# A change to a kernel

A Trainium2 kernel in Tile. Each change is traced through the code before it is run; then its result is given, and at the end why.

## The inputs

From the reference program:

~~~python
kernel_name = 'mk_adj_preln_d2_adj_512_4bbcff'
def setup_inputs(seed: int = 0):
    np.random.seed(seed)
    _w = jnp.asarray
    def _rec_inputs():
        import jax
        import jax.numpy as jnp
        _gk = jax.random.key(seed)
        x = -0.0003929 + 0.9999 * jax.random.normal(jax.random.fold_in(_gk, 1), (128, 128, 512), jnp.float32)
        _w = (1.0 + jnp.arange(128, dtype=jnp.float32)) ** -0.5
        _w = _w / _w.mean()
        _pij = jnp.clip(0.0625 * _w[:, None] * _w[None, :], 0.0, 1.0)
        _a = jax.random.uniform(jax.random.fold_in(_gk, 2), (128, 128)) < _pij
        _a = jnp.logical_or(_a, jnp.eye(128, dtype=bool))
        _af = _a.astype(jnp.float32)
        _af = _af * jax.random.uniform(jax.random.fold_in(_gk, 3), (128, 128), jnp.float32, 0.05, 1)
        adj = _af
        return x, adj
    x, adj = _rec_inputs()
    def _L0_gnn_setup():
        import jax, jax.numpy as jnp
        import numpy as np
        B, N, D, O = (8, 4096, 512, 512)
        key = jax.random.key(seed)
        k1, k2, k3, k4 = jax.random.split(key, 4)
        x = jax.random.normal(k1, (B, N, D), dtype=jnp.float32)
        adj = jax.random.uniform(k2, (N, N), dtype=jnp.float32)
        weight = jax.random.normal(k3, (D, O), dtype=jnp.float32) * 0.02
        bias = jax.random.normal(k4, (O,), dtype=jnp.float32) * 0.02
        return {'x': x, 'adj': adj, 'weight': weight, 'bias': bias}
    _L0_gnn_all = _L0_gnn_setup()
    _L0_gnn_in = {k: v for k, v in _L0_gnn_all.items() if k in ('weight', 'bias', )}
    del _L0_gnn_all
    def _L1_gnn_setup():
        import jax, jax.numpy as jnp
        import numpy as np
        B, N, D, H = (16, 1025, 512, 8)
        LN_EPS = 1e-05
        def _make_mask(key, n):
            n_proto = n - 1
            adj = jax.random.bernoulli(key, 0.03, (n_proto, n_proto)).astype(jnp.float32)
            adj = jnp.clip(adj + adj.T + jnp.eye(n_proto, dtype=jnp.float32), 0.0, 1.0)
            mask = jnp.zeros((n, n), dtype=jnp.float32)
            mask = mask.at[0, :].set(1.0).at[:, 0].set(1.0)
            mask = mask.at[1:, 1:].set(adj)
            return mask
        key = jax.random.key(seed)
        ks = jax.random.split(key, 7)
        s = 1.0 / np.sqrt(D)
        return {'x': jax.random.normal(ks[0], (B, N, D), dtype=jnp.float32), 'w_qkv': jax.random.uniform(ks[1], (D, 3 * D), dtype=jnp.float32, minval=-s, maxval=s), 'w_proj': jax.random.uniform(ks[2], (D, D), dtype=jnp.float32, minval=-s, maxval=s), 'b_proj': jnp.zeros((D,), dtype=jnp.float32), 'ln_gamma': jnp.ones((D,), dtype=jnp.float32), 'ln_beta': jnp.zeros((D,), dtype=jnp.float32), 'attn_mask': _make_mask(ks[3], N)}
    _L1_gnn_all = _L1_gnn_setup()
    _L1_gnn_in = {k: v for k, v in _L1_gnn_all.items() if k in ('w_qkv', 'w_proj', 'b_proj', 'ln_gamma', 'ln_beta', )}
    del _L1_gnn_all
    return {
        "x": x,
        "adj": adj,
        "L0_gnn_weight": _L0_gnn_in["weight"],
        "L0_gnn_bias": _L0_gnn_in["bias"],
        "L1_gnn_w_qkv": _L1_gnn_in["w_qkv"],
        "L1_gnn_w_proj": _L1_gnn_in["w_proj"],
        "L1_gnn_b_proj": _L1_gnn_in["b_proj"],
        "L1_gnn_ln_gamma": _L1_gnn_in["ln_gamma"],
        "L1_gnn_ln_beta": _L1_gnn_in["ln_beta"],
    }
~~~

## The kernel

This version passes the check below.

~~~python
import heapq
from contextlib import ExitStack
import concourse.bass as bass
import concourse.tile as tile
from concourse import mybir
from concourse.masks import make_identity
from concourse._compat import with_exitstack
F32 = mybir.dt.float32
AF = mybir.ActivationFunctionType
ALU = mybir.AluOpType
AX = mybir.AxisListType
P = 128
EPS = 1e-5
MASKED = 1e30
@with_exitstack
def kernel_body(
    ctx: ExitStack,
    tc: tile.TileContext,
    x: bass.AP,
    adj: bass.AP,
    w0: bass.AP,
    b0: bass.AP,
    w_qkv: bass.AP,
    w_proj: bass.AP,
    b_proj: bass.AP,
    gamma: bass.AP,
    beta: bass.AP,
    out: bass.AP,
):
    nc = tc.nc
    B, N, D = x.shape
    H = 8
    HD = D // H
    C = D // P
    G = 4
    Q, R = 4, 32
    assert N == P and HD * 2 == P and B % G == 0
    scale = HD ** -0.5
    const = ctx.enter_context(tc.tile_pool(name="const", bufs=1))
    work = ctx.enter_context(tc.tile_pool(name="work", bufs=2))
    stat = ctx.enter_context(tc.tile_pool(name="stat", bufs=4))
    dram = ctx.enter_context(tc.tile_pool(name="dram", bufs=3, space=bass.MemoryType.DRAM))
    psum = ctx.enter_context(tc.tile_pool(name="psum", bufs=2, space=bass.MemoryType.PSUM))
    ctx.enter_context(tc.manual_schedule())
    X, H0, YT, X1, X1D, H1, H1T, LEFT, QKT, V, S, PT, OT = ({} for _ in range(13))
    def mm_psum(name):
        return psum.tile([P, 512], F32, tag="mm", name=name)
    def load(i):
        X[i] = work.tile([P, D], F32, name="x", bufs=5)
        nc.sync.dma_start(out=X[i], in_=x[i])
    LOAD = 12
    for i in range(2):
        load(i)
    ident = const.tile([P, P], F32)
    make_identity(nc, ident)
    minus_half = const.tile([P, 1], F32)
    nc.vector.memset(minus_half, -0.5)
    adj_sb = const.tile([P, P], F32)
    nc.sync.dma_start(out=adj_sb, in_=adj)
    b0_b = const.tile([P, D], F32)
    nc.sync.dma_start(out=b0_b, in_=b0.partition_broadcast(P))
    w0_sb = const.tile([P, C, D], F32)
    nc.sync.dma_start(out=w0_sb, in_=w0.rearrange("(c p) o -> p c o", p=P))
    wqk_sb = const.tile([P, 7, 2, D], F32)
    wv_sb = const.tile([P, 7, 2, D // 2], F32)
    wp_sb = const.tile([P, C, D], F32)
    bp_b = const.tile([P, D], F32)
    gamma_b = const.tile([P, D], F32)
    beta_b = const.tile([P, D], F32)
    def load_layer1():
        for w, lo in ((wqk_sb, 0), (wv_sb, 2 * D)):
            n = w.shape[3]
            for k, row, col in ((0, 0, 0), (4, 0, 1), (5, 1, 0), (3, 1, 1)):
                nc.sync.dma_start(out=w[:, k], in_=w_qkv[row * 2 * P:(row + 1) * 2 * P, lo + col * n:lo + (col + 1) * n]
                                  .rearrange("(c p) o -> p c o", p=P))
        nc.sync.dma_start(out=wp_sb, in_=w_proj.rearrange("(c p) o -> p c o", p=P))
        for t, src in ((bp_b, b_proj), (gamma_b, gamma), (beta_b, beta)):
            nc.sync.dma_start(out=t, in_=src.partition_broadcast(P))
    def combine_weights():
        for w in (wqk_sb, wv_sb):
            nc.vector.tensor_tensor(w[:, 1], w[:, 4], w[:, 0], op=ALU.subtract)
            nc.vector.tensor_tensor(w[:, 2], w[:, 3], w[:, 1], op=ALU.subtract)
            nc.vector.tensor_tensor(w[:, 4], w[:, 3], w[:, 4], op=ALU.subtract)
            nc.vector.tensor_tensor(w[:, 6], w[:, 5], w[:, 2], op=ALU.subtract)
    adjT = const.tile([P, P], F32)
    pa = mm_psum("pa")
    nc.tensor.transpose(pa[:, :P], adj_sb, ident)
    nc.scalar.copy(adjT, pa[:, :P])
    maskb = const.tile([P, P], F32)
    edge = const.tile([P, P], F32)
    some = const.tile([P, 1], F32)
    nc.vector.tensor_scalar(edge, adj_sb, 0.0, None, op0=ALU.not_equal)
    nc.vector.tensor_reduce(some, edge, AX.X, ALU.max)
    nc.vector.reciprocal(some, some)
    nc.vector.tensor_scalar(some, some, 0.0, None, op0=ALU.mult)
    nc.vector.tensor_scalar(edge, edge, 1.0, MASKED, op0=ALU.subtract, op1=ALU.mult)
    nc.vector.tensor_scalar(maskb, edge, some, None, op0=ALU.add)
    def stats_of(src):
        st = stat.tile([P, nc.vector.BN_STATS_DIM], F32, name="st")
        nc.vector.bn_stats(st, src)
        mv = stat.tile([P, nc.vector.BN_AGGR_DIM], F32, name="mv")
        nc.vector.bn_aggr(mv, st)
        ve = stat.tile([P, 1], F32, name="ve")
        nc.vector.tensor_scalar(ve, mv[:, 1:2], EPS, None, op0=ALU.add)
        rs = stat.tile([P, 1], F32, name="rs")
        nc.gpsimd.tensor_tensor(rs, ve, minus_half, op=ALU.pow)
        return mv[:, 0:1], rs
    def exchange(t, dst, src):
        w = src.shape[2]
        d = dram.tile([P, Q, w], F32, name=f"d{w}")
        nc.sync.dma_start(out=d, in_=src)
        put(t + 3, exchange_back, dst, d)
    def exchange_back(dst, d):
        for q in range(Q):
            nc.sync.dma_start(out=dst[q * R:(q + 1) * R, :, :],
                              in_=d[:, q, :].rearrange("(n r) w -> r n w", n=Q))
    def relu_norm(dst, src, mean, rs):
        shift = stat.tile([P, 1], F32, name="shift")
        nc.vector.tensor_scalar(shift, mean, rs, -1.0, op0=ALU.mult, op1=ALU.mult)
        nc.scalar.activation(dst, src, AF.Relu, bias=shift, scale=rs)
    def norm0(i, t):
        x_ = X[i]
        h0 = H0[i] = work.tile([P, D], F32, name="h0", bufs=2)
        mv, rs = stats_of(x_)
        put(t + 3.5, relu_norm, h0, x_, mv, rs)
        put(t + 5, lambda: nc.gpsimd.tensor_tensor(x_, x_, b0_b, op=ALU.add))
    def mix(i, t):
        p = mm_psum("pmix")
        for c in range(C):
            nc.tensor.matmul(p[:, c * P:(c + 1) * P], lhsT=H0[i][:, c * P:(c + 1) * P], rhs=adjT,
                             start=True, stop=True)
        YT[i] = work.tile([P, C, P], F32, name="yT")
        put(t + 1, lambda: nc.scalar.copy(YT[i].rearrange("p c n -> p (c n)"), p))
        del H0[i]
    def layer0(i, t):
        p = mm_psum("pl0")
        for c in range(C):
            nc.tensor.matmul(p, lhsT=YT[i][:, c, :], rhs=w0_sb[:, c, :], start=(c == 0), stop=(c == C - 1))
        del YT[i]
        put(t + 3.7, norm1, i, t + 3.7, p)
    def norm1(i, t, p):
        X1[i] = work.tile([P, D], F32, name="x1", bufs=3)
        nc.vector.tensor_tensor(X1[i], p, X.pop(i), op=ALU.add)
        put(t + 3.5, norm1_out, i, t + 3.5, *stats_of(X1[i]))
    def norm1_out(i, t, mean, rs):
        h1 = work.tile([P, Q, C, R], F32, name="h1")
        relu_norm(h1.rearrange("p q c r -> p c q r"), X1[i].rearrange("p (c q r) -> p c q r", c=C, q=Q),
                  mean, rs)
        H1[i] = work.tile([P, Q, C * R], F32, name="h1x")
        exchange(t + 1.5, H1[i], h1.rearrange("p q c r -> p q (c r)"))
        nc.gpsimd.tensor_tensor(X1[i], X1[i], beta_b, op=ALU.add)
        X1D[i] = dram.tile([P, D], F32, name="x1d", bufs=14)
        nc.sync.dma_start(out=X1D[i], in_=X1.pop(i))
    def reload(i):
        X1[i] = work.tile([P, D], F32, name="x1b", bufs=2)
        nc.sync.dma_start(out=X1[i], in_=X1D.pop(i))
    def flip(i):
        g, j = divmod(i, G)
        if j == 0:
            H1T[g] = work.tile([P, C, G, P], F32, name="h1T")
        nc.vector.transpose(H1T[g][:, :, j, :].rearrange("p c (q r) -> p q c r", q=Q),
                            H1.pop(i).rearrange("p q (c r) -> p q c r", c=C))
    def left_factors(g):
        h = H1T[g]
        a11, a12, a21, a22 = (h[:, c:c + 2, b:b + 2, :] for b in (0, 2) for c in (0, 2))
        s1, s2, s3, s4 = (work.tile([P, 2, 2, P], F32, name=f"sum{k}", bufs=1) for k in range(4))
        nc.gpsimd.tensor_tensor(s1, a21, a22, op=ALU.add)
        nc.gpsimd.tensor_tensor(s2, s1, a11, op=ALU.subtract)
        nc.gpsimd.tensor_tensor(s4, a12, s2, op=ALU.subtract)
        nc.gpsimd.tensor_tensor(s3, a11, a21, op=ALU.subtract)
        LEFT[g] = (a11, s1, s2, s4, s3, a12, a22)
    def product(g, kind, k, p):
        left = LEFT[g][k]
        for half in range(2):
            for c in range(2):
                if kind == "v":
                    lhsT, rhs = left[:, c, half, :], wv_sb[:, k, c, :]
                else:
                    m = 2 * kind + half
                    lhsT, rhs = wqk_sb[:, k, c, m * P:(m + 1) * P], left[:, c].rearrange("p b n -> p (b n)")
                first = k in (0, 1, 5)
                nc.tensor.matmul(p[:, half, :], lhsT=lhsT, rhs=rhs, start=first and half == 0 and c == 0,
                                 stop=k in (3, 5, 6) and c == 1, skip_group_check=True)
    def chain(g):
        qa, qb = (work.tile([P, 2 * C, 2, P], F32, name="qkT", bufs=3) for _ in range(2))
        QKT[g] = (qa, qb)
        copy = nc.scalar.copy
        def add(c, p):
            nc.vector.tensor_tensor(c, p, c, op=ALU.add)
        for kind in (0, 1, "v"):
            if kind == "v":
                va, vb = (work.tile([P, 2, D], F32, name="v", bufs=3) for _ in range(2))
                V[g] = (va, vb)
                outs = [t[:, :, n * 2 * P:(n + 1) * 2 * P] for t in (va, vb) for n in range(2)]
            else:
                outs = [t[:, n * C + 2 * kind:n * C + 2 * kind + 2].rearrange("p m b n -> p m (b n)")
                        for t in (qa, qb) for n in range(2)]
            c11, c12, c21, c22 = outs
            banks = {}
            for k, (bank, f, c) in enumerate((("cx", copy, c11), ("cy", copy, c22), ("cx", copy, c12), ("cy", add, c12),
                                              ("cx", add, c22), ("cz", add, c11), ("cx", copy, c21))):
                t = yield
                if k in (0, 1, 5):
                    banks[bank] = psum.tile([P, 2, 2 * P], F32, tag=bank, name=bank, bufs=2 if bank == "cx" else 1)
                product(g, kind, k, banks[bank])
                put(t + 2, f, c, banks[bank])
    def scores(i, t):
        g, j = divmod(i, G)
        qk = QKT[g][j // 2]
        ps = [psum.tile([P, C, P], F32, tag="at", name=f"ps{e}") for e in range(2)]
        for c in range(C):
            for e in range(2):
                r = slice(e * HD, (e + 1) * HD)
                nc.tensor.matmul(ps[e][:, c, :], lhsT=qk[r, c, j % 2, :], rhs=qk[r, C + c, j % 2, :],
                                 start=True, stop=True)
        put(t + 1.2, softmax_mask, i, t + 1.2, ps)
    def softmax_mask(i, t, ps):
        s = work.tile([P, 2 * C, P], F32, name="s", bufs=1)
        m4 = maskb.unsqueeze(1).to_broadcast([P, C, P])
        for e in range(2):
            nc.vector.tensor_tensor(s[:, e * C:(e + 1) * C, :], ps[e], m4, op=ALU.add)
        mx = stat.tile([P, H], F32, name="mx")
        nc.vector.tensor_reduce(mx, s, AX.X, ALU.max)
        nc.vector.tensor_scalar(mx, mx, -scale, None, op0=ALU.mult)
        put(t + 3, softmax_exp, i, t + 3, s, mx)
    def softmax_exp(i, t, s, shift):
        e = work.tile([P, Q, H, R], F32, name="e", bufs=1)
        sm = stat.tile([P, H], F32, name="sm")
        def exps(heads):
            for h in heads:
                nc.scalar.activation(e[:, :, h, :], s[:, h, :].rearrange("p (q r) -> p q r", q=Q), AF.Exp,
                                     bias=shift[:, h:h + 1], scale=scale, accum_out=sm[:, h:h + 1])
        exps(range(H // 2))
        put(t + 2, exps, range(H // 2, H))
        put(t + 4.2, softmax_divide, i, t + 4.2, e, sm)
    def softmax_divide(i, t, e, sm):
        nc.vector.reciprocal(sm, sm)
        nc.gpsimd.tensor_tensor(e, e, sm.unsqueeze(1).unsqueeze(3).to_broadcast([P, Q, H, R]), op=ALU.mult)
        S[i] = work.tile([P, Q, H * R], F32, name="sx", bufs=1)
        exchange(t + 2, S[i], e.rearrange("p q h r -> p q (h r)"))
    def flip_probs(i):
        PT[i] = work.tile([P, 2 * C, P], F32, name="pT")
        nc.vector.transpose(PT[i].rearrange("p h (q r) -> p q h r", q=Q),
                            S.pop(i).rearrange("p q (h r) -> p q h r", h=H))
    def attend(i, t):
        v = V[i // G][i % G // 2][:, i % 2, :]
        p = mm_psum("po").rearrange("p (c n) -> p c n", c=C)
        for c in range(C):
            for e in range(2):
                h = (2 * c + e) * HD
                nc.tensor.matmul(p[e * HD:(e + 1) * HD, c, :], lhsT=v[:, h:h + HD],
                                 rhs=PT[i][:, e * C + c, :], start=True, stop=True)
        OT[i] = work.tile([P, C, P], F32, name="oT")
        put(t + 1.2, nc.scalar.copy, OT[i], p)
        del PT[i]
    def project(i, t):
        p = mm_psum("pp")
        for c in range(C):
            nc.tensor.matmul(p, lhsT=OT[i][:, c, :], rhs=wp_sb[:, c, :], start=(c == 0), stop=(c == C - 1))
        del OT[i]
        put(t + 3.7, finish, i, t + 3.7, p)
    def finish(i, t, p):
        o = work.tile([P, D], F32, name="o")
        nc.vector.tensor_tensor(o, p, bp_b, op=ALU.add)
        mean, rs = stats_of(o)
        t_ = work.tile([P, D], F32, name="t", bufs=2)
        nc.vector.scalar_tensor_tensor(t_, o, mean, gamma_b, op0=ALU.subtract, op1=ALU.mult)
        nc.gpsimd.tensor_tensor(o, o, X1.pop(i), op=ALU.add)
        put(t + 8, finish_out, i, t_, rs, o)
    def finish_out(i, t_, rs, o):
        nc.vector.scalar_tensor_tensor(t_, t_, rs, o, op0=ALU.mult, op1=ALU.add)
        nc.sync.dma_start(out=out[i], in_=t_)
    later = []
    def put(t, f, *a):
        heapq.heappush(later, (t, len(seq), f, a))
        seq.append(None)
    seq = []
    SLOT = 19.0
    def at(t, f, i, timed=True):
        if 0 <= i < B:
            put(t, f, i, *((t,) if timed else ()))
    def step(t, c):
        c.send(t)
    for i in range(-LOAD, B + 3):
        t = i * SLOT
        at(t, load, i + LOAD, False)
        if i == 2 - LOAD:
            put(t, load_layer1)
        at(t + 0.5, scores, i)
        at(t + 1, norm0, i + 10)
        at(t + 3, project, i - 2)
        at(t + 4, reload, i - 1, False)
        at(t + 8, mix, i + 9)
        at(t + 9, flip, i + 7, False)
        at(t + 11, layer0, i + 8)
        at(t + 11, flip_probs, i - 1, False)
        at(t + 15.8, attend, i - 1)
    def begin(g, t):
        c = chain(g)
        next(c)
        n = 0
        for j in range(G):
            for at_ in (1.5, 6.5, 9.2, 14.3, 17) + ((18,) if j == G - 1 else ()):
                put(t + j * SLOT + at_, steps, c, t + j * SLOT + at_)
    def steps(c, t):
        try:
            c.send(t)
        except StopIteration:
            pass
    put(-6 * SLOT, combine_weights)
    for g in range(B // G):
        t = ((g - 1) * G + 1) * SLOT
        put(t - 5, left_factors, g)
        put(t + 0.1, begin, g, t)
    while later:
        t, _, f, a = heapq.heappop(later)
        f(*a)
_INS = ["x", "adj", "L0_gnn_weight", "L0_gnn_bias", "L1_gnn_w_qkv", "L1_gnn_w_proj", "L1_gnn_b_proj",
        "L1_gnn_ln_gamma", "L1_gnn_ln_beta"]
_OUTS = [((128, 128, 512), "float32")]
def kernel(**inputs):
    import numpy as _np
    import concourse.bacc as _bacc
    import concourse.tile as _tile
    from concourse import mybir as _mybir
    from concourse.bass_utils import run_bass_kernel_spmd as _run
    nc = _bacc.Bacc("TRN2", target_bir_lowering=False, num_devices=1)
    arrays, args = {}, []
    for name in _INS:
        a = _np.ascontiguousarray(inputs[name])
        arrays[f"in_{name}_dram"] = a
        args.append(nc.dram_tensor(f"in_{name}_dram", a.shape, _mybir.dt.from_np(a.dtype), kind="ExternalInput").ap())
    for i, (shape, dtype) in enumerate(_OUTS):
        dt = _mybir.dt.from_np(_np.dtype(dtype))
        args.append(nc.dram_tensor(f"out_{i}_dram", shape, dt, kind="ExternalOutput").ap())
    with _tile.TileContext(nc) as tc:
        kernel_body(tc, *args)
    r = _run(nc, [arrays], core_ids=[0])
    got = tuple(r.results[0][f"out_{i}_dram"] for i in range(len(_OUTS)))
    return got[0]
~~~

## The check

Each version is built for the chip and then run in the instruction-level simulator with its race detector on. The run must end, and the outputs must be finite and agree with the reference within bounds. A version can fail by a data race, a semaphore race, a deadlock, NaN or inf, wrong values, a read of memory that it has not written, or a refusal by the build. The simulator fills memory that was never written with NaN and refuses most reads of bytes that still belong to an earlier tile. Tile gives a tile its slot at its first write; tiles of one tag take their slots in the order in which the code first writes them, while other ready work may be reordered; a deadlock over slots is found when the kernel is built.

## Change 1, to the kernel above

~~~diff
--- before.py
+++ after.py
@@ -34,67 +34,87 @@
     C = D // P
     G = 4
     Q, R = 4, 32
+    F = D // 2
     assert N == P and HD * 2 == P and B % G == 0
     scale = HD ** -0.5
     const = ctx.enter_context(tc.tile_pool(name="const", bufs=1))
     work = ctx.enter_context(tc.tile_pool(name="work", bufs=2))
-    stat = ctx.enter_context(tc.tile_pool(name="stat", bufs=4))
+    stat = ctx.enter_context(tc.tile_pool(name="stat", bufs=8))
     dram = ctx.enter_context(tc.tile_pool(name="dram", bufs=3, space=bass.MemoryType.DRAM))
-    psum = ctx.enter_context(tc.tile_pool(name="psum", bufs=2, space=bass.MemoryType.PSUM))
+    psum = ctx.enter_context(tc.tile_pool(name="psum", bufs=1, space=bass.MemoryType.PSUM))
     ctx.enter_context(tc.manual_schedule())
-    X, H0, YT, X1, X1D, H1, H1T, LEFT, QKT, V, S, PT, OT = ({} for _ in range(13))
-    def mm_psum(name):
-        return psum.tile([P, 512], F32, tag="mm", name=name)
+    X, H0, YT, X1, X1D, H1, H1T, WQ, QKT, V, S, PT, OT, O, X1B, LEFT0, LEFT1, LEFT2 = ({} for _ in range(18))
     def load(i):
-        X[i] = work.tile([P, D], F32, name="x", bufs=5)
+        X[i] = work.tile([P, D], F32, name="x", bufs=6)
         nc.sync.dma_start(out=X[i], in_=x[i])
-    LOAD = 12
     for i in range(2):
         load(i)
+    adj_sb = const.tile([P, P], F32)
+    nc.sync.dma_start(out=adj_sb, in_=adj)
+    w0_sb = const.tile([P, 7, 2, F], F32)
+    wp_sb = const.tile([P, 7, 2, F], F32)
+    b0_b = const.tile([P, D], F32)
+    bp_b = const.tile([P, D], F32)
+    gamma_b = const.tile([P, D], F32)
+    beta_b = const.tile([P, D], F32)
+    def block(w, row, col):
+        return w[row * F:(row + 1) * F, col:col + F].rearrange("(c p) o -> p c o", p=P)
+    def load_square(w_sb, w):
+        for k, row, col in ((0, 0, 0), (4, 0, F), (5, 1, 0), (3, 1, F)):
+            nc.sync.dma_start(out=w_sb[:, k], in_=block(w, row, col))
+    def broadcast(t, src):
+        nc.sync.dma_start(out=t, in_=src.partition_broadcast(P))
+    def combine(eng, b11, b12, b21, b22, t1, t2, t3, t4):
+        eng.tensor_tensor(t1, b12, b11, op=ALU.subtract)
+        eng.tensor_tensor(t2, b22, t1, op=ALU.subtract)
+        eng.tensor_tensor(t3, b22, b12, op=ALU.subtract)
+        eng.tensor_tensor(t4, b21, t2, op=ALU.subtract)
+    def combine_square(eng, w):
+        combine(eng, w[:, 0], w[:, 4], w[:, 5], w[:, 3], w[:, 1], w[:, 2], w[:, 4], w[:, 6])
+    load_square(w0_sb, w0)
+    for i in range(2, 4):
+        load(i)
+    broadcast(b0_b, b0)
+    KINDS = range(3)
+    def qkv_block(kind, row, col):
+        return block(w_qkv, row, 2 * D + col * F if kind == 2 else col * D + kind * F)
+    SUMS = {(kind, k): dram.tile([P, 2, F], F32, name=f"wt{kind}{k}", bufs=1) for kind in KINDS for k in (1, 2, 4, 6)}
+    def weight_tile(name, **kw):
+        return work.tile([P, 2, F], F32, name=name, **kw)
+    def combine_qkv(eng, kind):
+        b = []
+        for row, col in ((0, 0), (0, 1), (1, 0), (1, 1)):
+            t = weight_tile("wq", bufs=5)
+            nc.sync.dma_start(out=t, in_=qkv_block(kind, row, col))
+            b.append(t)
+        sums = [work.tile([P, D], F32, name=n, bufs=b_).rearrange("p (c o) -> p c o", c=2)
+                for n, b_ in (("o", 3), ("o", 3), ("t", 2), ("t", 2))]
+        combine(eng, *b, *sums)
+        for k, t in zip((1, 2, 4, 6), sums):
+            nc.sync.dma_start(out=SUMS[kind, k], in_=t)
+    def fetch(g, kind, k):
+        t = WQ[g, kind, k] = weight_tile("wq", bufs=5)
+        plain = {0: (0, 0), 3: (1, 1), 5: (1, 0)}
+        nc.sync.dma_start(out=t, in_=qkv_block(kind, *plain[k]) if k in plain else SUMS[kind, k])
     ident = const.tile([P, P], F32)
     make_identity(nc, ident)
     minus_half = const.tile([P, 1], F32)
     nc.vector.memset(minus_half, -0.5)
-    adj_sb = const.tile([P, P], F32)
-    nc.sync.dma_start(out=adj_sb, in_=adj)
-    b0_b = const.tile([P, D], F32)
-    nc.sync.dma_start(out=b0_b, in_=b0.partition_broadcast(P))
-    w0_sb = const.tile([P, C, D], F32)
-    nc.sync.dma_start(out=w0_sb, in_=w0.rearrange("(c p) o -> p c o", p=P))
-    wqk_sb = const.tile([P, 7, 2, D], F32)
-    wv_sb = const.tile([P, 7, 2, D // 2], F32)
-    wp_sb = const.tile([P, C, D], F32)
-    bp_b = const.tile([P, D], F32)
-    gamma_b = const.tile([P, D], F32)
-    beta_b = const.tile([P, D], F32)
-    def load_layer1():
-        for w, lo in ((wqk_sb, 0), (wv_sb, 2 * D)):
-            n = w.shape[3]
-            for k, row, col in ((0, 0, 0), (4, 0, 1), (5, 1, 0), (3, 1, 1)):
-                nc.sync.dma_start(out=w[:, k], in_=w_qkv[row * 2 * P:(row + 1) * 2 * P, lo + col * n:lo + (col + 1) * n]
-                                  .rearrange("(c p) o -> p c o", p=P))
-        nc.sync.dma_start(out=wp_sb, in_=w_proj.rearrange("(c p) o -> p c o", p=P))
-        for t, src in ((bp_b, b_proj), (gamma_b, gamma), (beta_b, beta)):
-            nc.sync.dma_start(out=t, in_=src.partition_broadcast(P))
-    def combine_weights():
-        for w in (wqk_sb, wv_sb):
-            nc.vector.tensor_tensor(w[:, 1], w[:, 4], w[:, 0], op=ALU.subtract)
-            nc.vector.tensor_tensor(w[:, 2], w[:, 3], w[:, 1], op=ALU.subtract)
-            nc.vector.tensor_tensor(w[:, 4], w[:, 3], w[:, 4], op=ALU.subtract)
-            nc.vector.tensor_tensor(w[:, 6], w[:, 5], w[:, 2], op=ALU.subtract)
     adjT = const.tile([P, P], F32)
-    pa = mm_psum("pa")
-    nc.tensor.transpose(pa[:, :P], adj_sb, ident)
-    nc.scalar.copy(adjT, pa[:, :P])
     maskb = const.tile([P, P], F32)
-    edge = const.tile([P, P], F32)
-    some = const.tile([P, 1], F32)
-    nc.vector.tensor_scalar(edge, adj_sb, 0.0, None, op0=ALU.not_equal)
-    nc.vector.tensor_reduce(some, edge, AX.X, ALU.max)
-    nc.vector.reciprocal(some, some)
-    nc.vector.tensor_scalar(some, some, 0.0, None, op0=ALU.mult)
-    nc.vector.tensor_scalar(edge, edge, 1.0, MASKED, op0=ALU.subtract, op1=ALU.mult)
-    nc.vector.tensor_scalar(maskb, edge, some, None, op0=ALU.add)
+    def turn_adj():
+        pa = psum.tile([P, P], F32, tag="at", name="pa", bufs=2)
+        nc.tensor.transpose(pa, adj_sb, ident)
+        nc.scalar.copy(adjT, pa)
+    def make_mask():
+        edge = const.tile([P, P], F32)
+        some = const.tile([P, 1], F32)
+        nc.vector.tensor_scalar(edge, adj_sb, 0.0, None, op0=ALU.not_equal)
+        nc.vector.tensor_reduce(some, edge, AX.X, ALU.max)
+        nc.vector.reciprocal(some, some)
+        nc.vector.tensor_scalar(some, some, 0.0, None, op0=ALU.mult)
+        nc.vector.tensor_scalar(edge, edge, 1.0, MASKED, op0=ALU.subtract, op1=ALU.mult)
+        nc.vector.tensor_scalar(maskb, edge, some, None, op0=ALU.add)
     def stats_of(src):
         st = stat.tile([P, nc.vector.BN_STATS_DIM], F32, name="st")
         nc.vector.bn_stats(st, src)
@@ -105,6 +125,10 @@
         rs = stat.tile([P, 1], F32, name="rs")
         nc.gpsimd.tensor_tensor(rs, ve, minus_half, op=ALU.pow)
         return mv[:, 0:1], rs
+    def relu_norm(dst, src, mean, rs):
+        shift = stat.tile([P, 1], F32, name="shift")
+        nc.vector.tensor_scalar(shift, mean, rs, -1.0, op0=ALU.mult, op1=ALU.mult)
+        nc.scalar.activation(dst, src, AF.Relu, bias=shift, scale=rs)
     def exchange(t, dst, src):
         w = src.shape[2]
         d = dram.tile([P, Q, w], F32, name=f"d{w}")
@@ -114,10 +138,30 @@
         for q in range(Q):
             nc.sync.dma_start(out=dst[q * R:(q + 1) * R, :, :],
                               in_=d[:, q, :].rearrange("(n r) w -> r n w", n=Q))
-    def relu_norm(dst, src, mean, rs):
-        shift = stat.tile([P, 1], F32, name="shift")
-        nc.vector.tensor_scalar(shift, mean, rs, -1.0, op0=ALU.mult, op1=ALU.mult)
-        nc.scalar.activation(dst, src, AF.Relu, bias=shift, scale=rs)
+    def left_factors(a11, a12, a21, a22, name):
+        s1, s2, s3, s4 = (work.tile(list(a11.shape), F32, name=f"{name}{k}", bufs=1) for k in range(4))
+        nc.gpsimd.tensor_tensor(s1, a21, a22, op=ALU.add)
+        nc.gpsimd.tensor_tensor(s2, s1, a11, op=ALU.subtract)
+        nc.gpsimd.tensor_tensor(s4, a12, s2, op=ALU.subtract)
+        nc.gpsimd.tensor_tensor(s3, a11, a21, op=ALU.subtract)
+        return a11, s1, s2, s4, s3, a12, a22
+    PLAN = (("x", "start", 0), ("y", "start", 3), ("x", "start", 1), ("y", "add", 1), ("x", "add", 3),
+            ("z", "add", 0), ("x", "start", 2))
+    def seven(tags, product, start, results, after):
+        banks = {}
+        for k, (b, how, n) in enumerate(PLAN):
+            t = yield
+            first = k in (0, 1, 5)
+            if first:
+                banks[b] = psum.tile([P, 2, F], F32, tag=tags[b], name=f"p{tags[b]}", bufs=2 if b == "z" else 1)
+            product(k, banks[b], first, k in (3, 5, 6))
+            if how == "start":
+                put(t + after, start, n, banks[b])
+            else:
+                put(t + after, add, results[n], banks[b])
+    def add(c, p):
+        nc.vector.tensor_tensor(c, p.rearrange("p a f -> p (a f)")[:, :c.shape[1]] if len(c.shape) == 2 else p, c,
+                                op=ALU.add)
     def norm0(i, t):
         x_ = X[i]
         h0 = H0[i] = work.tile([P, D], F32, name="h0", bufs=2)
@@ -125,22 +169,30 @@
         put(t + 3.5, relu_norm, h0, x_, mv, rs)
         put(t + 5, lambda: nc.gpsimd.tensor_tensor(x_, x_, b0_b, op=ALU.add))
     def mix(i, t):
-        p = mm_psum("pmix")
+        p = psum.tile([P, C, P], F32, tag="at", name="pmix", bufs=2)
         for c in range(C):
-            nc.tensor.matmul(p[:, c * P:(c + 1) * P], lhsT=H0[i][:, c * P:(c + 1) * P], rhs=adjT,
-                             start=True, stop=True)
-        YT[i] = work.tile([P, C, P], F32, name="yT")
-        put(t + 1, lambda: nc.scalar.copy(YT[i].rearrange("p c n -> p (c n)"), p))
+            nc.tensor.matmul(p[:, c, :], lhsT=H0[i][:, c * P:(c + 1) * P], rhs=adjT, start=True, stop=True)
         del H0[i]
-    def layer0(i, t):
-        p = mm_psum("pl0")
-        for c in range(C):
-            nc.tensor.matmul(p, lhsT=YT[i][:, c, :], rhs=w0_sb[:, c, :], start=(c == 0), stop=(c == C - 1))
-        del YT[i]
-        put(t + 3.7, norm1, i, t + 3.7, p)
-    def norm1(i, t, p):
-        X1[i] = work.tile([P, D], F32, name="x1", bufs=3)
-        nc.vector.tensor_tensor(X1[i], p, X.pop(i), op=ALU.add)
+        if i % 2 == 0:
+            YT[i // 2] = work.tile([P, C, 2, P], F32, name="yT")
+        put(t + 1, nc.scalar.copy, YT[i // 2][:, :, i % 2, :], p)
+    def pair_left(j, src, left, name):
+        y = src.pop(j)
+        left[j] = left_factors(y[:, 0:2, 0, :], y[:, 2:4, 0, :], y[:, 0:2, 1, :], y[:, 2:4, 1, :], name)
+    def pair_chain(left, w_sb, tiles, addend):
+        def product(k, p, first, last):
+            for c in range(2):
+                nc.tensor.matmul(p[:, 0, :], lhsT=left[k][:, c, :], rhs=w_sb[:, k, c, :], start=first and c == 0,
+                                 stop=last and c == 1, skip_group_check=True)
+        results = [t[:, n * F:(n + 1) * F] for t in tiles for n in range(2)]
+        def start(n, p):
+            nc.vector.tensor_tensor(results[n], p[:, 0, :], addend[n // 2][:, n % 2 * F:(n % 2 + 1) * F], op=ALU.add)
+        return seven({"x": "d0", "y": "d1", "z": "z"}, product, start, results, 1.0)
+    def layer0(j):
+        for b in (2 * j, 2 * j + 1):
+            X1[b] = work.tile([P, D], F32, name="x1", bufs=3)
+        return pair_chain(LEFT0.pop(j), w0_sb, (X1[2 * j], X1[2 * j + 1]), (X.pop(2 * j), X.pop(2 * j + 1)))
+    def norm1(i, t):
         put(t + 3.5, norm1_out, i, t + 3.5, *stats_of(X1[i]))
     def norm1_out(i, t, mean, rs):
         h1 = work.tile([P, Q, C, R], F32, name="h1")
@@ -149,65 +201,44 @@
         H1[i] = work.tile([P, Q, C * R], F32, name="h1x")
         exchange(t + 1.5, H1[i], h1.rearrange("p q c r -> p q (c r)"))
         nc.gpsimd.tensor_tensor(X1[i], X1[i], beta_b, op=ALU.add)
-        X1D[i] = dram.tile([P, D], F32, name="x1d", bufs=14)
+        X1D[i] = dram.tile([P, D], F32, name="x1d", bufs=16)
         nc.sync.dma_start(out=X1D[i], in_=X1.pop(i))
-    def reload(i):
-        X1[i] = work.tile([P, D], F32, name="x1b", bufs=2)
-        nc.sync.dma_start(out=X1[i], in_=X1D.pop(i))
     def flip(i):
         g, j = divmod(i, G)
         if j == 0:
             H1T[g] = work.tile([P, C, G, P], F32, name="h1T")
         nc.vector.transpose(H1T[g][:, :, j, :].rearrange("p c (q r) -> p q c r", q=Q),
                             H1.pop(i).rearrange("p q (c r) -> p q c r", c=C))
-    def left_factors(g):
-        h = H1T[g]
-        a11, a12, a21, a22 = (h[:, c:c + 2, b:b + 2, :] for b in (0, 2) for c in (0, 2))
-        s1, s2, s3, s4 = (work.tile([P, 2, 2, P], F32, name=f"sum{k}", bufs=1) for k in range(4))
-        nc.gpsimd.tensor_tensor(s1, a21, a22, op=ALU.add)
-        nc.gpsimd.tensor_tensor(s2, s1, a11, op=ALU.subtract)
-        nc.gpsimd.tensor_tensor(s4, a12, s2, op=ALU.subtract)
-        nc.gpsimd.tensor_tensor(s3, a11, a21, op=ALU.subtract)
-        LEFT[g] = (a11, s1, s2, s4, s3, a12, a22)
-    def product(g, kind, k, p):
-        left = LEFT[g][k]
-        for half in range(2):
-            for c in range(2):
-                if kind == "v":
-                    lhsT, rhs = left[:, c, half, :], wv_sb[:, k, c, :]
-                else:
-                    m = 2 * kind + half
-                    lhsT, rhs = wqk_sb[:, k, c, m * P:(m + 1) * P], left[:, c].rearrange("p b n -> p (b n)")
-                first = k in (0, 1, 5)
-                nc.tensor.matmul(p[:, half, :], lhsT=lhsT, rhs=rhs, start=first and half == 0 and c == 0,
-                                 stop=k in (3, 5, 6) and c == 1, skip_group_check=True)
-    def chain(g):
-        qa, qb = (work.tile([P, 2 * C, 2, P], F32, name="qkT", bufs=3) for _ in range(2))
-        QKT[g] = (qa, qb)
-        copy = nc.scalar.copy
-        def add(c, p):
-            nc.vector.tensor_tensor(c, p, c, op=ALU.add)
-        for kind in (0, 1, "v"):
-            if kind == "v":
-                va, vb = (work.tile([P, 2, D], F32, name="v", bufs=3) for _ in range(2))
-                V[g] = (va, vb)
-                outs = [t[:, :, n * 2 * P:(n + 1) * 2 * P] for t in (va, vb) for n in range(2)]
-            else:
-                outs = [t[:, n * C + 2 * kind:n * C + 2 * kind + 2].rearrange("p m b n -> p m (b n)")
-                        for t in (qa, qb) for n in range(2)]
-            c11, c12, c21, c22 = outs
-            banks = {}
-            for k, (bank, f, c) in enumerate((("cx", copy, c11), ("cy", copy, c22), ("cx", copy, c12), ("cy", add, c12),
-                                              ("cx", add, c22), ("cz", add, c11), ("cx", copy, c21))):
-                t = yield
-                if k in (0, 1, 5):
-                    banks[bank] = psum.tile([P, 2, 2 * P], F32, tag=bank, name=bank, bufs=2 if bank == "cx" else 1)
-                product(g, kind, k, banks[bank])
-                put(t + 2, f, c, banks[bank])
+    def group_left(g):
+        h = H1T.pop(g)
+        LEFT1[g] = left_factors(h[:, 0:2, 0:2, :], h[:, 2:4, 0:2, :], h[:, 0:2, 2:4, :], h[:, 2:4, 2:4, :], "hsum")
+    def qkv(g, kind):
+        if kind == 0:
+            QKT[g] = [work.tile([P, 2 * C, 2, P], F32, name="qkT", bufs=3) for _ in range(2)]
+        if kind == 2:
+            V[g] = [work.tile([P, 2, D], F32, name="v", bufs=3) for _ in range(2)]
+            results = [t[:, :, n * F:(n + 1) * F] for t in V[g] for n in range(2)]
+        else:
+            results = [t[:, n * C + 2 * kind:n * C + 2 * kind + 2].rearrange("p m b n -> p m (b n)")
+                       for t in QKT[g] for n in range(2)]
+        def product(k, p, first, last):
+            left, w = LEFT1[g][k], WQ.pop((g, kind, k))
+            for half in range(2):
+                for c in range(2):
+                    if kind == 2:
+                        lhsT, rhs = left[:, c, half, :], w[:, c, :]
+                    else:
+                        lhsT, rhs = w[:, c, half * P:(half + 1) * P], left[:, c].rearrange("p b n -> p (b n)")
+                    nc.tensor.matmul(p[:, half, :], lhsT=lhsT, rhs=rhs, start=first and half == 0 and c == 0,
+                                     stop=last and c == 1, skip_group_check=True)
+        def start(n, p):
+            nc.scalar.copy(results[n], p)
+        odd = (3 * g + kind) % 2
+        return seven({"x": f"c{odd}", "y": f"c{1 - odd}", "z": "z"}, product, start, results, 1.9)
     def scores(i, t):
         g, j = divmod(i, G)
         qk = QKT[g][j // 2]
-        ps = [psum.tile([P, C, P], F32, tag="at", name=f"ps{e}") for e in range(2)]
+        ps = [psum.tile([P, C, P], F32, tag="at", name=f"ps{e}", bufs=2) for e in range(2)]
         for c in range(C):
             for e in range(2):
                 r = slice(e * HD, (e + 1) * HD)
@@ -239,79 +270,110 @@
         S[i] = work.tile([P, Q, H * R], F32, name="sx", bufs=1)
         exchange(t + 2, S[i], e.rearrange("p q h r -> p q (h r)"))
     def flip_probs(i):
-        PT[i] = work.tile([P, 2 * C, P], F32, name="pT")
+        PT[i] = work.tile([P, 2 * C, P], F32, name="pT", bufs=1)
         nc.vector.transpose(PT[i].rearrange("p h (q r) -> p q h r", q=Q),
                             S.pop(i).rearrange("p q (h r) -> p q h r", h=H))
     def attend(i, t):
         v = V[i // G][i % G // 2][:, i % 2, :]
-        p = mm_psum("po").rearrange("p (c n) -> p c n", c=C)
+        p = psum.tile([P, C, P], F32, tag="at", name="po", bufs=2)
         for c in range(C):
             for e in range(2):
                 h = (2 * c + e) * HD
                 nc.tensor.matmul(p[e * HD:(e + 1) * HD, c, :], lhsT=v[:, h:h + HD],
                                  rhs=PT[i][:, e * C + c, :], start=True, stop=True)
-        OT[i] = work.tile([P, C, P], F32, name="oT")
-        put(t + 1.2, nc.scalar.copy, OT[i], p)
         del PT[i]
-    def project(i, t):
-        p = mm_psum("pp")
-        for c in range(C):
-            nc.tensor.matmul(p, lhsT=OT[i][:, c, :], rhs=wp_sb[:, c, :], start=(c == 0), stop=(c == C - 1))
-        del OT[i]
-        put(t + 3.7, finish, i, t + 3.7, p)
-    def finish(i, t, p):
-        o = work.tile([P, D], F32, name="o")
-        nc.vector.tensor_tensor(o, p, bp_b, op=ALU.add)
+        if i % 2 == 0:
+            OT[i // 2] = work.tile([P, C, 2, P], F32, name="oT")
+        put(t + 1.2, nc.scalar.copy, OT[i // 2][:, :, i % 2, :], p)
+    def project(j):
+        for b in (2 * j, 2 * j + 1):
+            O[b] = work.tile([P, D], F32, name="o", bufs=3)
+        return pair_chain(LEFT2.pop(j), wp_sb, (O[2 * j], O[2 * j + 1]), (bp_b, bp_b))
+    def reload(i):
+        X1B[i] = work.tile([P, D], F32, name="x1b", bufs=2)
+        nc.sync.dma_start(out=X1B[i], in_=X1D.pop(i))
+    def finish(i, t):
+        o = O.pop(i)
         mean, rs = stats_of(o)
         t_ = work.tile([P, D], F32, name="t", bufs=2)
         nc.vector.scalar_tensor_tensor(t_, o, mean, gamma_b, op0=ALU.subtract, op1=ALU.mult)
-        nc.gpsimd.tensor_tensor(o, o, X1.pop(i), op=ALU.add)
-        put(t + 8, finish_out, i, t_, rs, o)
+        nc.gpsimd.tensor_tensor(o, o, X1B.pop(i), op=ALU.add)
+        put(t + 6, finish_out, i, t_, rs, o)
     def finish_out(i, t_, rs, o):
         nc.vector.scalar_tensor_tensor(t_, t_, rs, o, op0=ALU.mult, op1=ALU.add)
         nc.sync.dma_start(out=out[i], in_=t_)
-    later = []
+    SLOT, FILL, DRAIN = 18.2, 7.0, 10.0
+    BEGIN, END = -3, B - 3
+    later, count = [], [0]
     def put(t, f, *a):
-        heapq.heappush(later, (t, len(seq), f, a))
-        seq.append(None)
-    seq = []
-    SLOT = 19.0
-    def at(t, f, i, timed=True):
-        if 0 <= i < B:
-            put(t, f, i, *((t,) if timed else ()))
-    def step(t, c):
-        c.send(t)
-    for i in range(-LOAD, B + 3):
-        t = i * SLOT
-        at(t, load, i + LOAD, False)
-        if i == 2 - LOAD:
-            put(t, load_layer1)
-        at(t + 0.5, scores, i)
-        at(t + 1, norm0, i + 10)
-        at(t + 3, project, i - 2)
-        at(t + 4, reload, i - 1, False)
-        at(t + 8, mix, i + 9)
-        at(t + 9, flip, i + 7, False)
-        at(t + 11, layer0, i + 8)
-        at(t + 11, flip_probs, i - 1, False)
-        at(t + 15.8, attend, i - 1)
-    def begin(g, t):
-        c = chain(g)
-        next(c)
-        n = 0
-        for j in range(G):
-            for at_ in (1.5, 6.5, 9.2, 14.3, 17) + ((18,) if j == G - 1 else ()):
-                put(t + j * SLOT + at_, steps, c, t + j * SLOT + at_)
-    def steps(c, t):
-        try:
-            c.send(t)
-        except StopIteration:
-            pass
-    put(-6 * SLOT, combine_weights)
+        count[0] += 1
+        heapq.heappush(later, (t, count[0], f, a))
+    def when(i, part):
+        n = SLOT if BEGIN <= i < END else FILL if i < BEGIN else DRAIN
+        s = (i * SLOT if BEGIN <= i <= END else BEGIN * SLOT + (i - BEGIN) * FILL if i < BEGIN
+             else END * SLOT + (i - END) * DRAIN)
+        return s + part * n
+    def at(i, part, f, n, top=B, timed=True):
+        if 0 <= n < top:
+            t = when(i, part)
+            put(t, f, n, *((t,) if timed else ()))
+    def run(make, times):
+        c = []
+        def step(t, k):
+            if k == 0:
+                c.append(make())
+                next(c[0])
+            try:
+                c[0].send(t)
+            except StopIteration:
+                pass
+        for k, t in enumerate(times):
+            put(t, step, t, k)
+    PAIR = (0.155, 0.30, 0.40, 0.54, 0.685, 0.79, 0.935)
+    for i in range(-11, B + 4):
+        at(i, 0.0, load, i + 13, timed=False)
+        at(i, 0.0, scores, i)
+        at(i, 0.35, mix, i + 10)
+        at(i, 0.45, flip_probs, i - 1, timed=False)
+        at(i, 0.52, norm0, i + 11)
+        at(i, 0.735, attend, i - 1)
+        if i % 2 == 0:
+            j = (i + 8) // 2
+            if 0 <= j < B // 2:
+                put(when(i - 1, 0.35) + 2, pair_left, j, YT, LEFT0, "ysum")
+                run(lambda j=j: layer0(j), [when(i, p) for p in PAIR])
+                at(i, 0.97, norm1, 2 * j)
+                at(i + 1, 0.3, norm1, 2 * j + 1)
+            for b in (i + 6, i + 7):
+                at(i, 0.57 + 0.05 * (b % 2), flip, b, timed=False)
+        else:
+            j = (i - 3) // 2
+            if 0 <= j < B // 2:
+                put(when(i - 1, 0.735) + 2, pair_left, j, OT, LEFT2, "osum")
+                run(lambda j=j: project(j), [when(i, p) for p in PAIR])
+                at(i, 0.5, reload, 2 * j, timed=False)
+                at(i, 0.8, reload, 2 * j + 1, timed=False)
+                at(i, 0.97, finish, 2 * j)
+                at(i + 1, 0.3, finish, 2 * j + 1)
+    steps = []
     for g in range(B // G):
-        t = ((g - 1) * G + 1) * SLOT
-        put(t - 5, left_factors, g)
-        put(t + 0.1, begin, g, t)
+        i = g * G - 3
+        put(when(i - 1, 0.72), group_left, g)
+        times = [when(i + n, p) for n in range(G) for p in (0.06, 0.205, 0.445, 0.59, 0.84) + ((0.97,) if n == 3 else ())]
+        for kind in KINDS:
+            run(lambda g=g, kind=kind: qkv(g, kind), times[7 * kind:7 * kind + 7])
+        steps += [(t, g, n // 7, n % 7) for n, t in enumerate(times)]
+    for n, (t, *a) in enumerate(steps):
+        put(steps[n - 4][0] + 0.1 if n >= 4 else t - 10, fetch, *a)
+    put(when(-11, 0.3), combine_square, nc.vector, w0_sb)
+    put(when(-10, 0.2), turn_adj)
+    put(when(-9, 0.9), make_mask)
+    for kind in KINDS:
+        put(when(-9 + kind, 0.1), combine_qkv, nc.gpsimd if kind else nc.vector, kind)
+    put(when(-6, 0.5), load_square, wp_sb, w_proj)
+    for t, src in ((beta_b, beta), (bp_b, b_proj), (gamma_b, gamma)):
+        put(when(-8, 0.5), broadcast, t, src)
+    put(when(-3, 0.5), combine_square, nc.gpsimd, wp_sb)
     while later:
         t, _, f, a = heapq.heappop(later)
         f(*a)
~~~

### Trace

1. The hunks in order.
   - Pools: `stat` goes to 8 bufs and `psum` to 1 by default. `x` goes to 6 bufs.
   - `w0_sb` and `wp_sb` become `[P,7,2,F]`. The resident qkv weights become a `wq` ring of 5 plus DRAM `SUMS`.
   - `turn_adj`, `make_mask` and a generic `seven` (tags c0, c1, d0, d1, z) appear.
   - Layer 0 and the projection run as batch pairs (`yT`, `oT`, `ysum`, `osum`).
   - `x1d` gets 16 bufs, `pT` gets 1, and `o` gets 3.
   - A new clock `when` and a new launch table replace the old ones.

2. PSUM: `[P,2,256]` and `[P,4,128]` F32 are 2 KiB, one bank each. The tags are at 2, d0 1, d1 1, c0 1, c1 1 and z 2. That is 8 banks of 8, so it fits exactly.

3. SBUF per partition.
   - const is 28672 for the two weight tiles, 8192 for the four vectors and about 2624 for the rest, 39488 in all.
   - work is x 12288, wq 10240, o 6144, t 4096, h0 4096, yT 8192, ysum 4096, x1 6144, h1 4096, h1x 4096, h1T 16384, hsum 8192, qkT 24576, v 12288, s/e/sx/pT 16384, oT 8192, osum 4096 and x1b 4096, 157696 in all.
   - stat is about 1800.
   - The total is near 199000, against about 212992 usable on the Trainium skill's SBUF page. There are over 13 KiB to spare.

4. Is the seven-product algebra kept for pairs?
   - `PLAN` maps to c11, c22, c12, add c12, add c22, add c11, c21, as the removed table did.
   - `combine` receives b11=w0, b12=w4, b21=w5, b22=w3 and overwrites w4 only after t1 has read it.
   - `pair_left` passes batch 0 halves, then batch 1 halves, and the results are t0 left, t0 right, t1 left, t1 right.
   - `start` adds `addend[n // 2]`, once per quarter, since n=0,3,1,2 each start once. The values agree.

5. Is the accumulation flag safe? `start` falls on k=0, 1, 5 with c==0, each on a fresh tile. Later products accumulate in the same bank, and the bank holds no other group with a start of its own. In `add`, the 2-D case flattens `p` and takes the first 256 columns, which is `p[:, 0, :]`, so the unwritten half is never read.

6. qkv weights.
   - Kind 0, col 1 gives offset D, the K columns. Kind 2 gives 2D+col·F.
   - `zip((1, 2, 4, 6), sums)` matches what `fetch` reads.
   - `combine_qkv` runs at slots -9, -8, -7, the last at about -82. The first fetch is at -53.5-10 = -63.5, so `SUMS` is written before it is read, and Tile tracks those DRAM tiles.

7. `wq` slots: fetch n is emitted at step n-4 plus 0.1, after that step's matmuls, so at most four live tiles meet five buffers. The first fetches fall at -63.5, -60.9, -56.5, -53.9 and -53.4, in order. The 21 steps per group (5+5+5+6) equal 7·3.

8. The bank c0/c1 alternation: kind 0 step 6 is at slot+3.73 and its copy at 5.63. The next kind's k=0 at 8.1 uses the former y bank and its k=1 at 10.74 the former x bank. Group end: the copy at 19.55 precedes the next k=1 at 21.9. All reads are emitted before reuse.

9. First trip of layer 0, with FILL 7.
   - norm0(0) is at slot -11, offset 3.64, with the relu at 7.14. `turn_adj` at (-10, .2) precedes mix(0) at (-10, .35).
   - mix(1) is at (-9, .35), its copy +1 and `pair_left` +2. layer0(0) starts at (-8, .155). `w0_sb` is combined at (-11, .3).
   - `X1[0]` finishes with k=5 at 5.53+1 = 6.53, before `norm1` at 6.79. `X1[1]` finishes at 7.545, before 9.1.
   - `beta_b` loads at (-8, .5), before its use at 10.29.

10. Exchange against `flip` in FILL: the even block's back-copy is at 6.79+3.5+1.5+3 = 14.79 and its flip at 17.99. The odd block's is at 17.1 and its flip at 18.34. Each flip is emitted after its data.

11. `hsum` has one buffer. `group_left` for the next group runs at (4g-4, .72), while the old group still has steps at .84 and .97. Are those sums still read? These are k=5 and k=6, which read a12 and a22, slices of `h1T` (2 bufs). The last sum, s3 at k=4, is read at .59. No live sum is overwritten.

12. qkT and v.
   - With 3 bufs, the new qb needs the old qa. scores(4g+1) is at slot 4g+1 start, and the new qb's first write follows k=1 at 3.73+1.9.
   - va is last read by attend(4g+1) in slot 4g+2, and the new vb is written in slot 4g+4. Group 0's QK ends in slot -1, before scores(0).

13. `x` slots, where the loads repeat. `for i in range(2, 4)` loads 2 and 3, then slot -11 calls load(-11+13) = load(2), and slot -10 load(3) again.
   - The first copies are never read, so they are dead after their DMA.
   - At load(4), slot -9, live tiles are 0, 1, 2', 3', plus two dead. load(5) fills the sixth slot.
   - load(6) at slot -7: X0 was last read by k=2 at offset 3.8 of slot -8, while X1 is still read at 7.545. That leaves 1, 2', 3', 4, 5 and the new one, six.
   - A strict ring would put x4 on X0's slot and stall the sync queue in front of the `wq` loads that the DVE's `combine_qkv` awaits, a cycle. Tile allocates from a free pool, so the dead slots serve.
   - Steady even slot: s+8..s+12 plus one is six. It closes with nothing to spare.

14. Tail, with DRAIN 10. The probability exchange returns at 13.4 after the scores and `flip_probs` is at 14.5. project(63) is at slot 129. finish(127) is at (130, .3), with `finish_out` +6. `osum`, `x1b` and `o` (3) are all released before the next pair.

15. Tag `at`: scores takes both, read at +1.2. mix at .35 is copied at +1, and attend at .735 is copied at +1.2 (8.55 < 10). GpSimd touches only SBUF in `combine` and `left_factors`, so PSUM stays off that engine.

16. No fault was met. The riskiest access is load(4) under tag `x`, closed by the dead first copies of x[2] and x[3] returning to the pool. The expectation is a build that finds slots and correct values, with slot order under `x` as the residual doubt.

Verdict before the run: it passes the check (chance of passing: 77 in 100).

### Result

The version passed the check.

## Why change 1 passed

A near version read memory that it had not written, or went out of bounds:

~~~text
RuntimeError: Attempt to read data for sbuf tensor oT_23369 (id: 5166) accessed memory that's potentially conflicting with
  - oT_22936 (line 286, id: 5090)
~~~

From that version to this one:

~~~diff
--- before.py
+++ after.py
@@ -341,5 +341,5 @@
             j = (i + 8) // 2
             if 0 <= j < B // 2:
-                put(when(i - 1, 0.5), pair_left, j, YT, LEFT0, "ysum")
+                put(when(i - 1, 0.35) + 2, pair_left, j, YT, LEFT0, "ysum")
                 run(lambda j=j: layer0(j), [when(i, p) for p in PAIR])
                 at(i, 0.97, norm1, 2 * j)
@@ -350,5 +350,5 @@
             j = (i - 3) // 2
             if 0 <= j < B // 2:
-                put(when(i - 1, 0.85), pair_left, j, OT, LEFT2, "osum")
+                put(when(i - 1, 0.735) + 2, pair_left, j, OT, LEFT2, "osum")
                 run(lambda j=j: project(j), [when(i, p) for p in PAIR])
                 at(i, 0.5, reload, 2 * j, timed=False)
~~~

It could most easily have broken in the last pairs, where slots shrink to `DRAIN` = 10. `attend` runs at part 0.735 and emits its copy into `OT[i // 2][:, :, i % 2, :]` at the fixed delay `t + 1.2`. `pair_left` reads both halves of that tile.

The near version placed it by fraction, `when(i - 1, 0.85)`. With `SLOT` = 18.2 the copy falls at 14.58 and the read at 15.47, which is in order. In a drain slot the copy falls at 8.55 and the read at 8.5, so the read is issued first.

This happens for j = 62 (batch 125, slot 126) and j = 63 (slot 128). The half for the odd batch is then unwritten under its new tile. The message fits: an `oT` read conflicts with an earlier `oT` tile, whose bytes the reused slot holds. It does not name the batch; j = 62 is likely.

`put(when(i - 1, 0.735) + 2, pair_left, j, OT, LEFT2, "osum")` fixes the read 0.8 after the copy for any slot length.

Deciding rule, from the code and the message: the order of emission is the order of dependency, so a read emitted before its write is not made to wait for it.

On a chip. No chip run of this version is shown, and a pass in the simulator leaves that open.

The trace in hindsight. Step 9 lists the copy at +1 and `pair_left` at +2, but only for `mix` and `yT`. Step 15 computes the `attend` copy at 8.55 and compares it with the end of the slot at 10, not with the `oT` read at 9.35, so the place where the near version broke was never tested directly. Step 13 rests on a free pool: a strict ring under `x` would stall at load(4). The pass settles that doubt, along with the slot and space counts of steps 2 and 3.

To carry over. When a schedule places a write at a fixed delay and its read by a fraction of a slot, and slot lengths differ between fill, steady and drain, compare the write's emission time with its first read at the shortest slot in which both occur.
